# A change to a kernel

A Trainium2 kernel in raw Bass. Each change is traced through the code before it is run; then its result is given, and at the end why.

## The kernel

This version passes the check below. Parts that the changes do not touch are left out, as marked.

~~~python
import concourse.bass as bass
from concourse import mybir
from contextlib import ExitStack
def adaln_ffn_kernel(
    nc: bass.Bass,
    x: bass.AP,
    mlp: bass.AP,
    kernels: bass.AP,
    latents: bass.AP,
    experts: bass.AP,
    up_w: bass.AP,
    down_w: bass.AP,
    affine: bass.AP,
    out: bass.AP,
):
    fp32 = mybir.dt.float32
    f32r = mybir.dt.float32r
    ALU = mybir.AluOpType
    ACT = mybir.ActivationFunctionType
    AX = mybir.AxisListType
    NB, C, HID = x.shape
    K = kernels.shape[0]
    D = mlp.shape[0]
    INT = up_w.shape[1]
    LAT = experts.shape[0]
    NE = latents.shape[1] - LAT
    P = 128
    G = P // C
    NT = NB // G
    TB = 4
    TOK = TB * P
    NBLK = NT // TB
    HC, IC, LC = HID // P, INT // P, LAT // P
    EPS = 1e-5
    GC = 96
    WB = 4
    UPC = INT // 4
    DNC = IC // 4
    UP_BANK = [m % WB for m in range(IC)]
    LAT_BANK = [0, 1]
    GATE_BANK = 2
    MIX_BANK = [3, 0, 2, 3]
    TOP_BANK = 1
    x_v = x.rearrange("(n g) c h -> (g c) n h", g=G)
    out_v = out.rearrange("(n g) c h -> (g c) n h", g=G)
    up_v = up_w.rearrange("(k p) n -> p k n", p=P)
# ... lines 47 to 49 left out
    aggb_dram = nc.dram_tensor("aggb_dram", (NB * C,), fp32).ap()
    ctx = ExitStack()
    with ctx:
        def sb(name, shape, dt=fp32):
            return ctx.enter_context(nc.sbuf_tensor(name, shape, dt))
        def sem(name):
            return ctx.enter_context(nc.semaphore(name))
        up_hi = sb("up_hi", [P, HC, INT], f32r)
        up_lo = sb("up_lo", [P, HC, INT], f32r)
        down_hi = sb("down_hi", [P, IC, HID], f32r)
        down_lo = sb("down_lo", [P, IC, HID], f32r)
# ... lines 61 to 64 left out
        gate_hl = sb("gate_hl", [P, HC, GC], f32r)
        h_hi = sb("h_hi", [P, HC, TOK], f32r)
        h_lo = sb("h_lo", [P, HC, TOK], f32r)
        sq_hi = sb("sq_hi", [P, IC, TOK], f32r)
        sq_lo = sb("sq_lo", [P, IC, TOK], f32r)
# ... lines 70 to 72 left out
        h_full = sb("h_full", [P, 2, TOK])
        relu_sq = sb("relu_sq", [P, 2, TOK])
        y_buf = sb("y_buf", [P, 2, HID])
# ... lines 76 to 78 left out
        x_beta = late[:, 0:TB * HID].rearrange("p (t n) -> p t n", t=TB)
        out_buf = late[:, TB * HID:2 * TB * HID].rearrange("p (t n) -> p t n", t=TB)
        top8 = sb("top8", [P, TB, NE])
        top2 = sb("top2", [P, TB])
        stats = sb("stats", [P, 6])
        mv = sb("mv", [P, 2])
        rstd = sb("rstd", [P, 1])
        agg = sb("agg", [P, NT, C])
        mix = sb("mix", [P, TB, P])
        agg_b = sb("agg_b", [P, NB * C])
        affine_sb = sb("affine_sb", [P, 2, HID])
        gamma_b = affine_sb[:, 0, :]
# ... lines 91 to 95 left out
        expert_T = experts_sb[:, :, 0:LAT]
        fc2_raw = experts_sb[:, :, LAT:LAT + HID]
# ... lines 98 to 106 left out
        bias_sb = kernels_sb[:, C * C:C * C + C]
# ... lines 108 to 111 left out
        att_T = sb("att_T", [K, NB])
# ... lines 113 to 121 left out
        half = sb("half", [P, 1])
        warm = sb("warm", [P, 1])
        ps = ctx.enter_context(nc.psum_tensor("ps", [P, 8, TOK], fp32))
        H1 = ps[:, 4, 64:64 + NB]
        H2 = ps[:, 4, 128:128 + NB]
        LOGIT = ps[0:NB, 4, 192:192 + K]
        ATT_T = ps[0:K, 4, 256:256 + NB]
        AGG_B = ps[:, 5, :]
        AGGB_ROWS = ps[0:NB, 4, 320:320 + C]
        Q = [ps[:, 6, :], ps[:, 7, :]]
        AGG = ps[:, 1, :].rearrange("p (c b) -> p c b", b=NB)
        def agg_src(q, g, tiles):
            return AGG[q * C:(q + 1) * C, :, g:tiles * G:G]
        def agg_part(g, q):
            return agg[g * C:(g + 1) * C, :, q:C:G].rearrange("i n c -> i c n")
        def mix_part(g, q):
            return mix[g * C:(g + 1) * C, :, g * C + q:(g + 1) * C:G].rearrange("i t c -> i c t")
        def shared(t):
            return ps[:, 4 + t % 2, :]
        def routed(t):
            return ps[:, 6 + t % 2, :]
        mlp_loaded = sem("mlp_loaded")
        kernels_loaded = sem("kernels_loaded")
        experts_loaded = sem("experts_loaded")
        x_loaded = sem("x_loaded")
# ... lines 147 to 150 left out
        stored = [sem(f"stored{t}") for t in range(TB)]
        zeroed = sem("zeroed")
        const_ready = sem("const_ready")
        dve_const = sem("dve_const")
# ... lines 155 to 166 left out
        q_done = sem("q_done")
        q_hi_ready = sem("q_hi_ready")
        q_lo_ready = sem("q_lo_ready")
# ... lines 170 to 172 left out
        rows_done = sem("rows_done")
        rows_copied = sem("rows_copied")
# ... lines 175 to 178 left out
        agg_act = sem("agg_act")
        agg_dve = sem("agg_dve")
        up_hi_ready = sem("up_hi_ready")
        up_lo_ready = sem("up_lo_ready")
# ... lines 183 to 190 left out
        h_ready = sem("h_ready")
        h_hi_ready = sem("h_hi_ready")
        h_lo_ready = sem("h_lo_ready")
        up_done = sem("up_done")
        relu_done = sem("relu_done")
# ... lines 196 to 205 left out
        top2_done = sem("top2_done")
        routed_done = sem("routed_done")
        scaled_done = sem("scaled_done")
        shared_done = sem("shared_done")
        y_done = sem("y_done")
        stats_done = sem("stats_done")
        mv_done = sem("mv_done")
        rstd_done = sem("rstd_done")
        gamma_done = sem("gamma_done")
        final_done = sem("final_done")
        xbeta_ready = sem("xbeta_ready")
        def wait_past(eng, semaphore, value):
            if not (isinstance(value, int) and value == 0):
                eng.wait_ge(semaphore, value)
        block = ctx.enter_context(nc.Block())
        @block.sync
        def _(sp):
            sp.dma_start(mlp_sb[:, :], mlp).then_inc(mlp_loaded, 16)
            sp.dma_start(kernels_sb[:, :], kernels).then_inc(kernels_loaded, 16)
            sp.dma_start(experts_sb[:, :, :], experts_v).then_inc(experts_loaded, 16)
            sp.dma_start(x_cur[:, :, :], x_v[:, 0:TB, :]).then_inc(x_loaded, 16)
            for i in range(4):
                sp.dma_start(up_raw[:, :, i * UPC:(i + 1) * UPC],
                             up_v[:, :, i * UPC:(i + 1) * UPC]).then_inc(up_loaded[i], 16)
            sp.wait_ge(rows_copied, 1)
            sp.dma_start(aggb_dram.rearrange("(b o) -> b o", o=C), aggb_rows[:, :]).then_inc(rows_stored, 16)
            sp.dma_start(latents_sb[:, :, :], latents_v).then_inc(latents_loaded, 16)
            sp.dma_start(affine_sb[:, :, :], affine.partition_broadcast(P)).then_inc(affine_loaded, 16)
            sp.wait_ge(rows_stored, 16)
            sp.dma_start(agg_b[:, TOK:], aggb_dram[TOK:].partition_broadcast(P)).then_inc(aggb_loaded, 16)
            sp.wait_ge(up_hi_ready, 4)
            sp.wait_ge(up_lo_ready, 4)
            for i in range(4):
                sp.dma_start(down_raw[:, i * DNC:(i + 1) * DNC, :],
                             down_v[:, i * DNC:(i + 1) * DNC, :]).then_inc(down_loaded[i], 16)
            def load_next_x(b):
                sp.wait_ge(mix_done, HC * (b + 1))
                sp.wait_ge(xbeta_ready, b + 1)
                sp.dma_start(x_cur[:, :, :], x_v[:, bass.ds((b + 1) * TB, TB), :]).then_inc(x_loaded, 16)
            def store_block(b):
                for t in range(TB):
                    sp.wait_ge(final_done, TB * b + t + 1)
                    sp.dma_start(out_v[:, bass.ds(b * TB + t, 1), :],
                                 out_buf[:, t:t + 1, :]).then_inc(stored[t], 16)
            with sp.Fori(0, NBLK - 1) as b:
                load_next_x(b)
                store_block(b)
            store_block(NBLK - 1)
            for t in range(TB):
                sp.wait_ge(stored[t], 16 * NBLK)
        @block.gpsimd
        def _(pool):
            nc.gpsimd.memset(ident[:, :], 0.0).then_inc(zeroed, 1)
            nc.gpsimd.memset(pick[:, :], 0.0).then_inc(zeroed, 1)
            pool.wait_ge(zeroed, 2)
            nc.gpsimd.affine_select(out=ident[:, :], in_=ident[:, :], compare_op=ALU.not_equal, fill=1.0,
                                    base=0, pattern=[[-1, P]], channel_multiplier=1).then_inc(const_ready, 1)
            nc.gpsimd.affine_select(out=pick[:, :], in_=pick[:, :], compare_op=ALU.not_equal, fill=1.0,
                                    base=0, pattern=[[-1, NE]], channel_multiplier=1).then_inc(zeroed, 1)
            pool.wait_ge(zeroed, 3)
            nc.gpsimd.affine_select(out=pick[:, :], in_=pick[:, :], compare_op=ALU.not_equal, fill=1.0,
                                    base=-NE, pattern=[[-1, NE]], channel_multiplier=1).then_inc(const_ready, 1)
            nc.gpsimd.memset(mix[:, :, :], 0.0).then_inc(const_ready, 1)
            nc.gpsimd.memset(half[:, :], -0.5).then_inc(const_ready, 1)
            pool.wait_ge(attT_copied, 1)
            nc.gpsimd.tensor_tensor(
                att_bias.rearrange("k (b o) -> k b o", o=C),
                att_T[:, 0:TOK // C].unsqueeze(2).to_broadcast([K, TOK // C, C]),
                bias_sb.unsqueeze(1).to_broadcast([K, TOK // C, C]), ALU.mult).then_inc(attb_ready, 1)
            pool.wait_ge(fc1_hi_ready, 1)
            nc.gpsimd.tensor_tensor(fc1_lo[:, :, :], fc1_raw, fc1_hi[:, :, :].bitcast(fp32),
                                    ALU.subtract).then_inc(fc1_lo_ready, 1)
            pool.wait_ge(gate_hi_ready, 1)
            nc.gpsimd.tensor_tensor(gate_hl[:, :, NE:2 * NE], gate_raw, gate_hl[:, :, 0:NE].bitcast(fp32),
                                    ALU.subtract).then_inc(gate_lo_ready, 1)
            pool.wait_ge(agg_act, 2 * G)
            pool.wait_ge(agg_dve, 2 * G)
            def next_mix(b):
                pool.wait_ge(mix_done, HC * (b + 1))
                pool.wait_ge(xbeta_ready, b + 1)
                for g in range(G):
                    if g > 0:
                        pool.wait_ge(mix_ready, G * b + g)
                    r = slice(g * C, (g + 1) * C)
                    nc.gpsimd.tensor_copy(mix[r, :, r], agg[r, bass.ds((b + 1) * TB, TB), :]).then_inc(mix_ready, 1)
            def x_plus_beta(b):
                pool.wait_ge(x_loaded, 16 * (b + 1))
                wait_past(pool, final_done, TB * b)
                nc.gpsimd.tensor_tensor(x_beta, x_cur[:, :, :],
                                        beta_b.unsqueeze(1).to_broadcast([P, TB, HID]),
                                        ALU.add).then_inc(xbeta_ready, 1)
            def inverse_deviations(b):
                for t in range(TB):
                    pool.wait_ge(mv_done, 2 * (TB * b + t + 1))
                    nc.gpsimd.tensor_tensor(rstd[:, :], mv[:, 1:2], half[:, :], ALU.pow).then_inc(rstd_done, 1)
            pool.wait_ge(affine_loaded, 16)
            pool.wait_ge(down_hi_ready, 2)
            pool.wait_ge(down_lo_ready, 2)
            def pool_block(b):
                x_plus_beta(b)
                next_mix(b)
                pool.wait_ge(mix_ready, G * (b + 1))
                inverse_deviations(b)
            pool_block(0)
            with pool.Fori(1, NBLK - 1) as b:
                pool_block(b)
            x_plus_beta(NBLK - 1)
            inverse_deviations(NBLK - 1)
        @block.scalar
        def _(act):
            act.wait_ge(dve_const, 1)
            nc.scalar.activation(warm[:, :], warm[:, :], ACT.Gelu).then_inc(warmed, 1)
            act.wait_ge(mlp_loaded, 16)
# ... lines 319 to 326 left out
            nc.scalar.activation(att[:, :], LOGIT, ACT.Exp, bias=neg_max[:, :],
                                 accum_out=exp_sum[:, :]).then_inc(exp_done, 1)
            def split_up(i):
                cols = slice(i * UPC, (i + 1) * UPC)
                act.wait_ge(up_loaded[i], 16)
                nc.scalar.copy(up_hi[:, :, cols], up_raw[:, :, cols]).then_inc(up_hi_ready, 1)
            def q_high(lc):
                act.wait_ge(q_done, lc + 1)
                nc.scalar.copy(q_hi[:, lc, :], Q[lc]).then_inc(q_hi_ready, 1)
            def mix_high(b):
                for c in range(HC):
                    act.wait_ge(h_ready, HC * b + c + 1)
                    nc.scalar.copy(h_hi[:, c, :], h_full[:, c % 2, :]).then_inc(h_hi_ready, 1)
            act.wait_ge(const_ready, 3)
            act.wait_ge(agg_done, 1)
            for q in (0, 1):
                for g in range(G):
                    nc.scalar.copy(mix_part(g, q), agg_src(q, g, TB)).then_inc(mix0_act, 1)
            act.wait_ge(aggb_done, 1)
            nc.scalar.copy(agg_b[:, 0:TOK], AGG_B).then_inc(aggb_copied, 1)
            split_up(0)
            mix_high(0)
            act.wait_ge(rows_done, 1)
            nc.scalar.copy(aggb_rows[:, :], AGGB_ROWS).then_inc(rows_copied, 1)
            split_up(1)
            split_up(2)
            split_up(3)
            for q in (0, 1):
                for g in range(G):
                    nc.scalar.copy(agg_part(g, q), agg_src(q, g, NT)).then_inc(agg_act, 1)
            act.wait_ge(latents_loaded, 16)
            nc.scalar.copy(fc1_hi[:, :, :], fc1_raw).then_inc(fc1_hi_ready, 1)
            act.wait_ge(dve_const, 2)
            nc.scalar.copy(gate_hl[:, :, 0:NE], gate_raw).then_inc(gate_hi_ready, 1)
            def relu_square(b, m):
                act.wait_ge(up_done, IC * b + m + 1)
                wait_past(act, sq_lo_ready, IC * b + max(m - 1, 0))
                nc.scalar.activation(relu_sq[:, m % 2, :], ps[:, UP_BANK[m], :], ACT.Relu).then_inc(relu_done, 1)
                act.wait_ge(relu_done, IC * b + m + 1)
                nc.scalar.activation(relu_sq[:, m % 2, :], relu_sq[:, m % 2, :], ACT.Square).then_inc(square_done, 1)
            def latent_gate(b):
                for lc in range(LC):
                    act.wait_ge(lat_done, LC * b + lc + 1)
                    nc.scalar.copy(lat_hi[:, lc, :], ps[:, LAT_BANK[lc], :]).then_inc(lat_hi_ready, 1)
                act.wait_ge(gate_done, b + 1)
                nc.scalar.copy(gate_sb, ps[0:2 * NE, GATE_BANK, :]).then_inc(gate_copied, 1)
            def scale_routed(b):
                act.wait_ge(top2_done, b + 1)
                for t in range(TB):
                    act.wait_ge(routed_done, TB * b + t + 1)
                    wait_past(act, final_done, TB * b + max(t - 1, 0))
                    nc.scalar.mul(y_buf[:, t % 2, :], routed(t), top2[:, t:t + 1]).then_inc(scaled_done, 1)
            def down_high(i):
                ks = slice(i * DNC, (i + 1) * DNC)
                act.wait_ge(down_loaded[i], 16)
                nc.scalar.copy(down_hi[:, ks, :], down_raw[:, ks, :]).then_inc(down_hi_ready, 1)
            for m in range(IC):
                relu_square(0, m)
                if m in (0, 1):
                    q_high(m)
                if m in (2, 3, 4, 5):
                    down_high(m - 2)
            latent_gate(0)
# ... lines 390 to 402 left out
        def _(dve):
            nc.vector.memset(warm[:, :], 0.0).then_inc(dve_const, 1)
            nc.vector.memset(gate_hl[:, :, :].bitcast(mybir.dt.uint32), 0).then_inc(dve_const, 1)
            nc.vector.memset(ones[:, :], 1.0).then_inc(dve_const, 1)
            dve.wait_ge(logit_done, 1)
            nc.vector.tensor_reduce(neg_max[:, :], LOGIT, AX.X, ALU.max, negate=True).then_inc(max_done, 1)
            dve.wait_ge(exp_done, 1)
            nc.vector.reciprocal(exp_inv[:, :], exp_sum[:, :]).then_inc(inv_done, 1)
            dve.wait_ge(inv_done, 1)
            nc.vector.tensor_scalar(att[:, :], att[:, :], exp_inv[:, :], None, ALU.mult).then_inc(att_done, 1)
            dve.wait_ge(attT_done, 1)
            nc.vector.tensor_copy(att_T[:, :], ATT_T).then_inc(attT_copied, 1)
            def split_up(i):
                cols = slice(i * UPC, (i + 1) * UPC)
                dve.wait_ge(up_hi_ready, i + 1)
                nc.vector.tensor_tensor(up_lo[:, :, cols], up_raw[:, :, cols],
                                        up_hi[:, :, cols].bitcast(fp32), ALU.subtract).then_inc(up_lo_ready, 1)
            def q_low(lc):
                dve.wait_ge(q_hi_ready, lc + 1)
                nc.vector.tensor_tensor(q_lo[:, lc, :], Q[lc], q_hi[:, lc, :].bitcast(fp32),
                                        ALU.subtract).then_inc(q_lo_ready, 1)
            def mix_bias(b, c):
                dve.wait_ge(mix_done, HC * b + c + 1)
                wait_past(dve, h_hi_ready, HC * b + max(c - 1, 0))
                wait_past(dve, h_lo_ready, HC * b + max(c - 1, 0))
                nc.vector.tensor_tensor(h_full[:, c % 2, :], ps[:, MIX_BANK[c], :],
                                        agg_b[:, bass.ds(b * TOK, TOK)], ALU.add).then_inc(h_ready, 1)
            def mix_low(b, c):
                dve.wait_ge(h_hi_ready, HC * b + c + 1)
                nc.vector.tensor_tensor(h_lo[:, c, :], h_full[:, c % 2, :], h_hi[:, c, :].bitcast(fp32),
                                        ALU.subtract).then_inc(h_lo_ready, 1)
            dve.wait_ge(const_ready, 3)
            dve.wait_ge(agg_done, 1)
            for q in (2, 3):
                for g in range(G):
                    nc.vector.tensor_copy(mix_part(g, q), agg_src(q, g, TB)).then_inc(mix0_dve, 1)
            dve.wait_ge(aggb_copied, 1)
            mix_bias(0, 0)
            mix_bias(0, 1)
            split_up(0)
            mix_low(0, 0)
            mix_bias(0, 2)
            mix_low(0, 1)
            mix_bias(0, 3)
            mix_low(0, 2)
            mix_low(0, 3)
            split_up(1)
            split_up(2)
            split_up(3)
            for q in (2, 3):
                for g in range(G):
                    nc.vector.tensor_copy(agg_part(g, q), agg_src(q, g, NT)).then_inc(agg_dve, 1)
            def split_square(b, m):
                dve.wait_ge(square_done, IC * b + m + 1)
                nc.vector.tensor_copy(sq_hi[:, m, :], relu_sq[:, m % 2, :]).then_inc(sq_hi_ready, 1)
                dve.wait_ge(sq_hi_ready, IC * b + m + 1)
                nc.vector.tensor_tensor(sq_lo[:, m, :], relu_sq[:, m % 2, :], sq_hi[:, m, :].bitcast(fp32),
                                        ALU.subtract).then_inc(sq_lo_ready, 1)
            def latent_low(b):
                for lc in range(LC):
                    dve.wait_ge(lat_hi_ready, LC * b + lc + 1)
                    nc.vector.tensor_tensor(lat_lo[:, lc, :], ps[:, LAT_BANK[lc], :],
                                            lat_hi[:, lc, :].bitcast(fp32), ALU.subtract).then_inc(lat_lo_ready, 1)
            def top_two(b):
                dve.wait_ge(gate_lo_ready, 1)
                dve.wait_ge(logits_done, b + 1)
                for t in range(TB):
                    nc.vector.max(out=top8[:, t, :], in_=ps[:, TOP_BANK, t * NE:(t + 1) * NE]).then_inc(top8_done, 1)
                dve.wait_ge(top8_done, TB * (b + 1))
                nc.vector.tensor_tensor(top2[:, :], top8[:, :, 0], top8[:, :, 1], ALU.add).then_inc(top2_done, 1)
            def normalise(b, t):
                n = TB * b + t + 1
                y = y_buf[:, t % 2, :]
                dve.wait_ge(scaled_done, n)
                dve.wait_ge(shared_done, n)
                nc.vector.tensor_tensor(y, shared(t), y, ALU.add).then_inc(y_done, 1)
                dve.wait_ge(y_done, n)
                nc.vector.bn_stats(out=stats[:, :], in_=y).then_inc(stats_done, 1)
                dve.wait_ge(affine_loaded, 16)
                dve.wait_ge(stats_done, n)
                nc.vector.bn_aggr(out=mv[:, :], in_=stats[:, :]).then_inc(mv_done, 1)
                dve.wait_ge(mv_done, 2 * n - 1)
                nc.vector.tensor_scalar(mv[:, 1:2], mv[:, 1:2], EPS, None, ALU.add).then_inc(mv_done, 1)
                nc.vector.scalar_tensor_tensor(out=y, in0=y, scalar=mv[:, 0:1], in1=gamma_b,
                                               op0=ALU.subtract, op1=ALU.mult).then_inc(gamma_done, 1)
                dve.wait_ge(gamma_done, n)
                dve.wait_ge(rstd_done, n)
                dve.wait_ge(xbeta_ready, b + 1)
                wait_past(dve, stored[t], 16 * b)
                nc.vector.scalar_tensor_tensor(out=out_buf[:, t, :], in0=y, scalar=rstd[:, :],
                                               in1=x_beta[:, t, :], op0=ALU.mult,
                                               op1=ALU.add).then_inc(final_done, 1)
            def down_low(i):
                ks = slice(i * DNC, (i + 1) * DNC)
                dve.wait_ge(down_hi_ready, i + 1)
                nc.vector.tensor_tensor(down_lo[:, ks, :], down_raw[:, ks, :], down_hi[:, ks, :].bitcast(fp32),
                                        ALU.subtract).then_inc(down_lo_ready, 1)
            for m in range(IC):
                split_square(0, m)
                if m in (0, 1):
                    q_low(m)
                if m in (2, 3, 4, 5):
                    down_low(m - 2)
            latent_low(0)
# ... lines 507 to 534 left out
                split_square(NBLK - 1, m)
            latent_low(NBLK - 1)
            top_two(NBLK - 1)
            for t in range(TB):
                normalise(NBLK - 1, t)
        @block.tensor
        def _(pe):
            pe.wait_ge(mlp_loaded, 16)
            nc.tensor.matmul(H1, w0_sb, cond_T, start=True, stop=True).then_inc(h1_done, 1)
            pe.wait_ge(gelu_done, 1)
            nc.tensor.matmul(H2, w1_sb, hid1[:, :], start=True, stop=True).then_inc(h2_done, 1)
            pe.wait_ge(kernels_loaded, 16)
            pe.wait_ge(dve_const, 3)
            pe.wait_ge(gelu_done, 2)
            nc.tensor.matmul(LOGIT, hid2[:, :], w2_sb, start=True, stop=False)
            nc.tensor.matmul(LOGIT, ones[0:1, 0:NB], b2_sb, start=False, stop=True).then_inc(logit_done, 1)
            def fold_expert(lc):
                for m in range(LC):
                    last = nc.tensor.matmul(Q[lc], expert_T[:, m, lc * P:(lc + 1) * P], fc2_raw[:, m, :],
                                            start=(m == 0), stop=(m == LC - 1))
                last.then_inc(q_done, 1)
            pe.wait_ge(const_ready, 1)
            pe.wait_ge(att_done, 1)
            nc.tensor.transpose(ATT_T, att[:, :], ident[0:NB, 0:NB]).then_inc(attT_done, 1)
            pe.wait_ge(attT_copied, 1)
            for c in range(C // G):
                last = nc.tensor.matmul(AGG[:, c, :], weight_sb[:, c * P:(c + 1) * P], att_T[:, :],
                                        start=True, stop=True)
            last.then_inc(agg_done, 1)
            pe.wait_ge(attb_ready, 1)
            nc.tensor.matmul(AGG_B, ones[:, :], att_bias, start=True, stop=True).then_inc(aggb_done, 1)
            nc.tensor.matmul(AGGB_ROWS, att_T[:, :], bias_sb, start=True, stop=True).then_inc(rows_done, 1)
            def mix_chunk(b, c):
                for t in range(TB):
                    last = nc.tensor.matmul(ps[:, MIX_BANK[c], t * P:(t + 1) * P],
                                            x_cur[:, t, c * P:(c + 1) * P], mix[:, t, :], start=True, stop=True)
                last.then_inc(mix_done, 1)
            pe.wait_ge(x_loaded, 16)
            pe.wait_ge(mix0_act, 2 * G)
            pe.wait_ge(mix0_dve, 2 * G)
            mix_chunk(0, 0)
            mix_chunk(0, 1)
            mix_chunk(0, 2)
            pe.wait_ge(h_ready, 1)
            mix_chunk(0, 3)
            pe.wait_ge(experts_loaded, 16)
            fold_expert(0)
            fold_expert(1)
            def three_products(dst, a_hi, a_lo, b_hi, b_lo, first, last):
                nc.tensor.matmul(dst, a_hi, b_hi, start=first, stop=False)
                nc.tensor.matmul(dst, a_hi, b_lo, start=False, stop=False)
                return nc.tensor.matmul(dst, a_lo, b_hi, start=False, stop=last)
            def up_product(b, first_block=False):
                for m in range(IC):
                    cols = slice(m * P, (m + 1) * P)
                    if first_block and m % 2 == 0:
                        pe.wait_ge(up_lo_ready, m * P // UPC + 1)
                    if m == 1:
                        wait_past(pe, top2_done, b)
                        if first_block:
                            pe.wait_ge(agg_act, 2 * G)
                            pe.wait_ge(agg_dve, 2 * G)
                    if m >= WB:
                        pe.wait_ge(relu_done, IC * b + m - WB + 1)
                    for c in range(HC):
                        if m == 0:
                            pe.wait_ge(h_hi_ready, HC * b + c + 1)
                            pe.wait_ge(h_lo_ready, HC * b + c + 1)
                        last = three_products(ps[:, UP_BANK[m], :], up_hi[:, c, cols], up_lo[:, c, cols],
                                              h_hi[:, c, :], h_lo[:, c, :], c == 0, c == HC - 1)
                    last.then_inc(up_done, 1)
            def latent_product(b):
                for lc in range(LC):
                    cols = slice(lc * P, (lc + 1) * P)
                    pe.wait_ge(relu_done, IC * b + WB + lc + 1)
                    for c in range(HC):
                        last = three_products(ps[:, LAT_BANK[lc], :], fc1_hi[:, c, cols], fc1_lo[:, c, cols],
                                              h_hi[:, c, :], h_lo[:, c, :], c == 0, c == HC - 1)
                    last.then_inc(lat_done, 1)
            def gate_product(b):
                pe.wait_ge(relu_done, IC * b + WB + LC + 1)
                for c in range(HC):
                    nc.tensor.matmul(ps[0:GC, GATE_BANK, :], gate_hl[:, c, :], h_hi[:, c, :],
                                     start=(c == 0), stop=False)
                    last = nc.tensor.matmul(ps[0:GC, GATE_BANK, :], gate_hl[:, c, :], h_lo[:, c, :],
                                            start=False, stop=(c == HC - 1))
                last.then_inc(gate_done, 1)
            def logits_to_rows(b):
                pe.wait_ge(lat_lo_ready, LC * b + 2)
                pe.wait_ge(gate_copied, b + 1)
                for t in range(TB):
                    last = nc.tensor.matmul(ps[:, TOP_BANK, t * NE:(t + 1) * NE],
                                            gate_sb[:, t * P:(t + 1) * P], pick[:, :],
                                            start=True, stop=True)
                last.then_inc(logits_done, 1)
            def down_product(b, first_block=False):
                for t in range(TB):
                    rows = slice(t * P, (t + 1) * P)
                    wait_past(pe, y_done, TB * b + max(t - 1, 0))
                    for lc in range(LC):
                        if t == 0:
                            pe.wait_ge(lat_hi_ready, LC * b + lc + 1)
                            pe.wait_ge(lat_lo_ready, LC * b + lc + 1)
                        last = three_products(routed(t), lat_hi[:, lc, rows], lat_lo[:, lc, rows],
                                              q_hi[:, lc, :], q_lo[:, lc, :], lc == 0, lc == LC - 1)
                    last.then_inc(routed_done, 1)
                    for m in range(IC):
                        if t == 0:
                            if first_block and m % DNC == 0:
                                pe.wait_ge(down_lo_ready, m // DNC + 1)
                            pe.wait_ge(sq_lo_ready, IC * b + m + 1)
                        last = three_products(shared(t), sq_hi[:, m, rows], sq_lo[:, m, rows],
                                              down_hi[:, m, :], down_lo[:, m, :], m == 0, m == IC - 1)
                    last.then_inc(shared_done, 1)
            def block_of(b, first_block=False, last_block=False):
                up_product(b, first_block)
                if first_block:
                    pe.wait_ge(fc1_lo_ready, 1)
                latent_product(b)
                if first_block:
                    pe.wait_ge(gate_lo_ready, 1)
                gate_product(b)
                if last_block:
                    logits_to_rows(b)
                else:
                    pe.wait_ge(x_loaded, 16 * (b + 2))
                    pe.wait_ge(mix_ready, G * (b + 1))
                    pe.wait_ge(relu_done, IC * (b + 1))
                    mix_chunk(b + 1, 0)
                    pe.wait_ge(lat_lo_ready, LC * b + 1)
                    mix_chunk(b + 1, 1)
                    logits_to_rows(b)
                    mix_chunk(b + 1, 2)
                    pe.wait_ge(h_ready, HC * (b + 1) + 1)
                    mix_chunk(b + 1, 3)
                down_product(b, first_block)
            block_of(0, first_block=True)
            with pe.Fori(1, NBLK - 1) as b:
                block_of(b)
            block_of(NBLK - 1, last_block=True)
_OUTS = [((64, 32, 512), 'float32')]
def kernel(x, cond_128, L0_cond_W0, L0_cond_b0, L0_cond_W1, L0_cond_b1, L0_cond_W2, L0_cond_b2, L0_cond_weight,
# ... lines 677 to 700 left out
    for name, value in ins.items():
        v = _np.ascontiguousarray(value)
        arrays[f"in_{name}_dram"] = v
        args.append(nc.dram_tensor(f"in_{name}_dram", v.shape, _mybir.dt.from_np(v.dtype), kind="ExternalInput").ap())
    for i, (shape, dtype) in enumerate(_OUTS):
        dt = _mybir.dt.from_np(_np.dtype(dtype))
        args.append(nc.dram_tensor(f"out_{i}_dram", shape, dt, kind="ExternalOutput").ap())
# ... lines 708 to 712 left out
~~~

## The check

Each version is built for the chip and then run in the instruction-level simulator with its race detector on. The run must end, and the outputs must be finite and agree with the reference within bounds. A version can fail by a data race, a semaphore race, a deadlock, NaN or inf, wrong values, a read of memory that it has not written, or a refusal by the build. The simulator fills memory that was never written with NaN and refuses most reads of bytes that still belong to an earlier tile.

## Change 1, to the kernel above

~~~diff
--- before.py
+++ after.py
@@ -40,6 +40,7 @@
     LAT_BANK = [0, 1]
     GATE_BANK = 2
     MIX_BANK = [3, 0, 2, 3]
+    MIX0_BANK = [6, 7, 4, 6]
     TOP_BANK = 1
     x_v = x.rearrange("(n g) c h -> (g c) n h", g=G)
     out_v = out.rearrange("(n g) c h -> (g c) n h", g=G)
@@ -81,6 +82,7 @@
         top8 = sb("top8", [P, TB, NE])
         top2 = sb("top2", [P, TB])
         stats = sb("stats", [P, 6])
+        last_stats = sb("last_stats", [P, 2, 6])
         mv = sb("mv", [P, 2])
         rstd = sb("rstd", [P, 1])
         agg = sb("agg", [P, NT, C])
@@ -126,10 +128,11 @@
         H2 = ps[:, 4, 128:128 + NB]
         LOGIT = ps[0:NB, 4, 192:192 + K]
         ATT_T = ps[0:K, 4, 256:256 + NB]
-        AGG_B = ps[:, 5, :]
-        AGGB_ROWS = ps[0:NB, 4, 320:320 + C]
+        IDLE = ps[0:GC, 0, 0:2 * GC]
+        AGG_B = ps[:, 1, :]
+        AGGB_ROWS = ps[0:NB, 3, 0:C]
         Q = [ps[:, 6, :], ps[:, 7, :]]
-        AGG = ps[:, 1, :].rearrange("p (c b) -> p c b", b=NB)
+        AGG = ps[:, 5, :].rearrange("p (c b) -> p c b", b=NB)
         def agg_src(q, g, tiles):
             return AGG[q * C:(q + 1) * C, :, g:tiles * G:G]
         def agg_part(g, q):
@@ -242,17 +245,22 @@
                 sp.wait_ge(mix_done, HC * (b + 1))
                 sp.wait_ge(xbeta_ready, b + 1)
                 sp.dma_start(x_cur[:, :, :], x_v[:, bass.ds((b + 1) * TB, TB), :]).then_inc(x_loaded, 16)
-            def store_block(b):
-                for t in range(TB):
+            def store_block(b, tiles=TB):
+                for t in range(tiles):
                     sp.wait_ge(final_done, TB * b + t + 1)
                     sp.dma_start(out_v[:, bass.ds(b * TB + t, 1), :],
                                  out_buf[:, t:t + 1, :]).then_inc(stored[t], 16)
             with sp.Fori(0, NBLK - 1) as b:
                 load_next_x(b)
                 store_block(b)
-            store_block(NBLK - 1)
-            for t in range(TB):
+            store_block(NBLK - 1, TB - 1)
+            for half in (0, 1):
+                cols = slice(half * HID // 2, (half + 1) * HID // 2)
+                sp.wait_ge(final_done, NT + half)
+                sp.dma_start(out_v[:, NT - 1:NT, cols], out_buf[:, TB - 1:TB, cols]).then_inc(stored[TB - 1], 16)
+            for t in range(TB - 1):
                 sp.wait_ge(stored[t], 16 * NBLK)
+            sp.wait_ge(stored[TB - 1], 16 * (NBLK + 1))
         @block.gpsimd
         def _(pool):
             nc.gpsimd.memset(ident[:, :], 0.0).then_inc(zeroed, 1)
@@ -333,10 +341,12 @@
             def q_high(lc):
                 act.wait_ge(q_done, lc + 1)
                 nc.scalar.copy(q_hi[:, lc, :], Q[lc]).then_inc(q_hi_ready, 1)
-            def mix_high(b):
-                for c in range(HC):
+            def mix_high(b, chunks=range(HC)):
+                for c in chunks:
                     act.wait_ge(h_ready, HC * b + c + 1)
                     nc.scalar.copy(h_hi[:, c, :], h_full[:, c % 2, :]).then_inc(h_hi_ready, 1)
+            q_high(0)
+            split_up(0)
             act.wait_ge(const_ready, 3)
             act.wait_ge(agg_done, 1)
             for q in (0, 1):
@@ -344,11 +354,11 @@
                     nc.scalar.copy(mix_part(g, q), agg_src(q, g, TB)).then_inc(mix0_act, 1)
             act.wait_ge(aggb_done, 1)
             nc.scalar.copy(agg_b[:, 0:TOK], AGG_B).then_inc(aggb_copied, 1)
-            split_up(0)
-            mix_high(0)
             act.wait_ge(rows_done, 1)
             nc.scalar.copy(aggb_rows[:, :], AGGB_ROWS).then_inc(rows_copied, 1)
+            mix_high(0, [0])
             split_up(1)
+            mix_high(0, [1, 2, 3])
             split_up(2)
             split_up(3)
             for q in (0, 1):
@@ -382,8 +392,8 @@
                 nc.scalar.copy(down_hi[:, ks, :], down_raw[:, ks, :]).then_inc(down_hi_ready, 1)
             for m in range(IC):
                 relu_square(0, m)
-                if m in (0, 1):
-                    q_high(m)
+                if m == 1:
+                    q_high(1)
                 if m in (2, 3, 4, 5):
                     down_high(m - 2)
             latent_gate(0)
@@ -423,30 +433,32 @@
                                         ALU.subtract).then_inc(q_lo_ready, 1)
             def mix_bias(b, c):
                 dve.wait_ge(mix_done, HC * b + c + 1)
+                bank = MIX0_BANK[c] if isinstance(b, int) and b == 0 else MIX_BANK[c]
                 wait_past(dve, h_hi_ready, HC * b + max(c - 1, 0))
                 wait_past(dve, h_lo_ready, HC * b + max(c - 1, 0))
-                nc.vector.tensor_tensor(h_full[:, c % 2, :], ps[:, MIX_BANK[c], :],
+                nc.vector.tensor_tensor(h_full[:, c % 2, :], ps[:, bank, :],
                                         agg_b[:, bass.ds(b * TOK, TOK)], ALU.add).then_inc(h_ready, 1)
             def mix_low(b, c):
                 dve.wait_ge(h_hi_ready, HC * b + c + 1)
                 nc.vector.tensor_tensor(h_lo[:, c, :], h_full[:, c % 2, :], h_hi[:, c, :].bitcast(fp32),
                                         ALU.subtract).then_inc(h_lo_ready, 1)
+            q_low(0)
             dve.wait_ge(const_ready, 3)
             dve.wait_ge(agg_done, 1)
             for q in (2, 3):
                 for g in range(G):
                     nc.vector.tensor_copy(mix_part(g, q), agg_src(q, g, TB)).then_inc(mix0_dve, 1)
+            split_up(0)
             dve.wait_ge(aggb_copied, 1)
             mix_bias(0, 0)
+            mix_low(0, 0)
             mix_bias(0, 1)
-            split_up(0)
-            mix_low(0, 0)
+            split_up(1)
             mix_bias(0, 2)
             mix_low(0, 1)
             mix_bias(0, 3)
             mix_low(0, 2)
             mix_low(0, 3)
-            split_up(1)
             split_up(2)
             split_up(3)
             for q in (2, 3):
@@ -492,6 +504,31 @@
                 nc.vector.scalar_tensor_tensor(out=out_buf[:, t, :], in0=y, scalar=rstd[:, :],
                                                in1=x_beta[:, t, :], op0=ALU.mult,
                                                op1=ALU.add).then_inc(final_done, 1)
+            def normalise_last():
+                b, t = NBLK - 1, TB - 1
+                n = NT
+                y = y_buf[:, t % 2, :]
+                halves = [slice(0, HID // 2), slice(HID // 2, HID)]
+                dve.wait_ge(scaled_done, n)
+                for i, cols in enumerate(halves):
+                    dve.wait_ge(shared_done, n + i)
+                    nc.vector.tensor_tensor(y[:, cols], shared(t)[:, cols], y[:, cols], ALU.add).then_inc(y_done, 1)
+                    dve.wait_ge(y_done, n + i)
+                    nc.vector.bn_stats(out=last_stats[:, i, :], in_=y[:, cols]).then_inc(stats_done, 1)
+                dve.wait_ge(stats_done, n + 1)
+                nc.vector.bn_aggr(out=mv[:, :], in_=last_stats[:, :, :]).then_inc(mv_done, 1)
+                dve.wait_ge(mv_done, 2 * n - 1)
+                nc.vector.tensor_scalar(mv[:, 1:2], mv[:, 1:2], EPS, None, ALU.add).then_inc(mv_done, 1)
+                nc.vector.scalar_tensor_tensor(out=y, in0=y, scalar=mv[:, 0:1], in1=gamma_b,
+                                               op0=ALU.subtract, op1=ALU.mult).then_inc(gamma_done, 1)
+                dve.wait_ge(gamma_done, n)
+                dve.wait_ge(rstd_done, n)
+                dve.wait_ge(xbeta_ready, b + 1)
+                dve.wait_ge(stored[t], 16 * b)
+                for cols in halves:
+                    nc.vector.scalar_tensor_tensor(out=out_buf[:, t, cols], in0=y[:, cols], scalar=rstd[:, :],
+                                                   in1=x_beta[:, t, cols], op0=ALU.mult,
+                                                   op1=ALU.add).then_inc(final_done, 1)
             def down_low(i):
                 ks = slice(i * DNC, (i + 1) * DNC)
                 dve.wait_ge(down_hi_ready, i + 1)
@@ -499,8 +536,8 @@
                                         ALU.subtract).then_inc(down_lo_ready, 1)
             for m in range(IC):
                 split_square(0, m)
-                if m in (0, 1):
-                    q_low(m)
+                if m == 1:
+                    q_low(1)
                 if m in (2, 3, 4, 5):
                     down_low(m - 2)
             latent_low(0)
@@ -535,73 +572,100 @@
                 split_square(NBLK - 1, m)
             latent_low(NBLK - 1)
             top_two(NBLK - 1)
-            for t in range(TB):
+            for t in range(TB - 1):
                 normalise(NBLK - 1, t)
+            normalise_last()
         @block.tensor
         def _(pe):
+            def stay_warm(n):
+                for i in range(n):
+                    nc.tensor.matmul(IDLE, gate_hl[:, 0, :], gate_hl[:, 1:3, :], start=True, stop=True)
+            def fold_expert(lc, half):
+                cols = slice(half * HID // 2, (half + 1) * HID // 2)
+                for m in range(LC):
+                    last = nc.tensor.matmul(Q[lc][:, cols], expert_T[:, m, lc * P:(lc + 1) * P],
+                                            fc2_raw[:, m, cols], start=(m == 0), stop=(m == LC - 1))
+                return last
+            pe.wait_ge(dve_const, 3)
+            stay_warm(11)
             pe.wait_ge(mlp_loaded, 16)
             nc.tensor.matmul(H1, w0_sb, cond_T, start=True, stop=True).then_inc(h1_done, 1)
+            stay_warm(4)
             pe.wait_ge(gelu_done, 1)
             nc.tensor.matmul(H2, w1_sb, hid1[:, :], start=True, stop=True).then_inc(h2_done, 1)
+            stay_warm(6)
             pe.wait_ge(kernels_loaded, 16)
-            pe.wait_ge(dve_const, 3)
             pe.wait_ge(gelu_done, 2)
             nc.tensor.matmul(LOGIT, hid2[:, :], w2_sb, start=True, stop=False)
             nc.tensor.matmul(LOGIT, ones[0:1, 0:NB], b2_sb, start=False, stop=True).then_inc(logit_done, 1)
-            def fold_expert(lc):
-                for m in range(LC):
-                    last = nc.tensor.matmul(Q[lc], expert_T[:, m, lc * P:(lc + 1) * P], fc2_raw[:, m, :],
-                                            start=(m == 0), stop=(m == LC - 1))
-                last.then_inc(q_done, 1)
+            pe.wait_ge(experts_loaded, 16)
+            fold_expert(0, 0)
             pe.wait_ge(const_ready, 1)
             pe.wait_ge(att_done, 1)
             nc.tensor.transpose(ATT_T, att[:, :], ident[0:NB, 0:NB]).then_inc(attT_done, 1)
+            fold_expert(0, 1).then_inc(q_done, 1)
             pe.wait_ge(attT_copied, 1)
             for c in range(C // G):
                 last = nc.tensor.matmul(AGG[:, c, :], weight_sb[:, c * P:(c + 1) * P], att_T[:, :],
                                         start=True, stop=True)
             last.then_inc(agg_done, 1)
+            nc.tensor.matmul(AGGB_ROWS, att_T[:, :], bias_sb, start=True, stop=True).then_inc(rows_done, 1)
             pe.wait_ge(attb_ready, 1)
             nc.tensor.matmul(AGG_B, ones[:, :], att_bias, start=True, stop=True).then_inc(aggb_done, 1)
-            nc.tensor.matmul(AGGB_ROWS, att_T[:, :], bias_sb, start=True, stop=True).then_inc(rows_done, 1)
-            def mix_chunk(b, c):
+            def mix_chunk(b, c, bank):
                 for t in range(TB):
-                    last = nc.tensor.matmul(ps[:, MIX_BANK[c], t * P:(t + 1) * P],
+                    last = nc.tensor.matmul(ps[:, bank, t * P:(t + 1) * P],
                                             x_cur[:, t, c * P:(c + 1) * P], mix[:, t, :], start=True, stop=True)
                 last.then_inc(mix_done, 1)
+            pe.wait_ge(q_lo_ready, 1)
             pe.wait_ge(x_loaded, 16)
             pe.wait_ge(mix0_act, 2 * G)
             pe.wait_ge(mix0_dve, 2 * G)
-            mix_chunk(0, 0)
-            mix_chunk(0, 1)
-            mix_chunk(0, 2)
-            pe.wait_ge(h_ready, 1)
-            mix_chunk(0, 3)
-            pe.wait_ge(experts_loaded, 16)
-            fold_expert(0)
-            fold_expert(1)
+            mix_chunk(0, 0, MIX0_BANK[0])
+            mix_chunk(0, 1, MIX0_BANK[1])
+            mix_chunk(0, 2, MIX0_BANK[2])
             def three_products(dst, a_hi, a_lo, b_hi, b_lo, first, last):
                 nc.tensor.matmul(dst, a_hi, b_hi, start=first, stop=False)
                 nc.tensor.matmul(dst, a_hi, b_lo, start=False, stop=False)
                 return nc.tensor.matmul(dst, a_lo, b_hi, start=False, stop=last)
-            def up_product(b, first_block=False):
+            def up_chunk(m, c):
+                cols = slice(m * P, (m + 1) * P)
+                return three_products(ps[:, UP_BANK[m], :], up_hi[:, c, cols], up_lo[:, c, cols],
+                                      h_hi[:, c, :], h_lo[:, c, :], c == 0, c == HC - 1)
+            def up_first_block():
+                for c in range(HC):
+                    pe.wait_ge(h_hi_ready, c + 1)
+                    pe.wait_ge(h_lo_ready, c + 1)
+                    for m in range(WB):
+                        if c == 0:
+                            pe.wait_ge(up_lo_ready, m * P // UPC + 1)
+                        if c == 0 and m == 3:
+                            pe.wait_ge(rows_copied, 1)
+                        last = up_chunk(m, c)
+                        if c == HC - 1:
+                            last.then_inc(up_done, 1)
+                    if c == 0:
+                        mix_chunk(0, 3, MIX0_BANK[3])
+                for half in (0, 1):
+                    last = fold_expert(1, half)
+                last.then_inc(q_done, 1)
+                for m in range(WB, IC):
+                    pe.wait_ge(up_lo_ready, m * P // UPC + 1)
+                    pe.wait_ge(relu_done, m - WB + 1)
+                    for c in range(HC):
+                        last = up_chunk(m, c)
+                    last.then_inc(up_done, 1)
+            def up_product(b):
                 for m in range(IC):
-                    cols = slice(m * P, (m + 1) * P)
-                    if first_block and m % 2 == 0:
-                        pe.wait_ge(up_lo_ready, m * P // UPC + 1)
                     if m == 1:
-                        wait_past(pe, top2_done, b)
-                        if first_block:
-                            pe.wait_ge(agg_act, 2 * G)
-                            pe.wait_ge(agg_dve, 2 * G)
+                        pe.wait_ge(top2_done, b)
                     if m >= WB:
                         pe.wait_ge(relu_done, IC * b + m - WB + 1)
                     for c in range(HC):
                         if m == 0:
                             pe.wait_ge(h_hi_ready, HC * b + c + 1)
                             pe.wait_ge(h_lo_ready, HC * b + c + 1)
-                        last = three_products(ps[:, UP_BANK[m], :], up_hi[:, c, cols], up_lo[:, c, cols],
-                                              h_hi[:, c, :], h_lo[:, c, :], c == 0, c == HC - 1)
+                        last = up_chunk(m, c)
                     last.then_inc(up_done, 1)
             def latent_product(b):
                 for lc in range(LC):
@@ -627,7 +691,7 @@
                                             gate_sb[:, t * P:(t + 1) * P], pick[:, :],
                                             start=True, stop=True)
                 last.then_inc(logits_done, 1)
-            def down_product(b, first_block=False):
+            def down_product(b, first_block=False, last_block=False):
                 for t in range(TB):
                     rows = slice(t * P, (t + 1) * P)
                     wait_past(pe, y_done, TB * b + max(t - 1, 0))
@@ -638,6 +702,20 @@
                         last = three_products(routed(t), lat_hi[:, lc, rows], lat_lo[:, lc, rows],
                                               q_hi[:, lc, :], q_lo[:, lc, :], lc == 0, lc == LC - 1)
                     last.then_inc(routed_done, 1)
+                    if last_block and t == 0:
+                        logits_to_rows(b)
+                    if first_block and t == 1:
+                        pe.wait_ge(agg_act, 2 * G)
+                        pe.wait_ge(agg_dve, 2 * G)
+                    if last_block and t == TB - 1:
+                        for half in (0, 1):
+                            cols = slice(half * HID // 2, (half + 1) * HID // 2)
+                            for m in range(IC):
+                                last = three_products(shared(t)[:, cols], sq_hi[:, m, rows], sq_lo[:, m, rows],
+                                                      down_hi[:, m, cols], down_lo[:, m, cols],
+                                                      m == 0, m == IC - 1)
+                            last.then_inc(shared_done, 1)
+                        continue
                     for m in range(IC):
                         if t == 0:
                             if first_block and m % DNC == 0:
@@ -647,27 +725,27 @@
                                               down_hi[:, m, :], down_lo[:, m, :], m == 0, m == IC - 1)
                     last.then_inc(shared_done, 1)
             def block_of(b, first_block=False, last_block=False):
-                up_product(b, first_block)
                 if first_block:
+                    up_first_block()
                     pe.wait_ge(fc1_lo_ready, 1)
+                else:
+                    up_product(b)
                 latent_product(b)
                 if first_block:
                     pe.wait_ge(gate_lo_ready, 1)
                 gate_product(b)
-                if last_block:
-                    logits_to_rows(b)
-                else:
+                if not last_block:
                     pe.wait_ge(x_loaded, 16 * (b + 2))
                     pe.wait_ge(mix_ready, G * (b + 1))
                     pe.wait_ge(relu_done, IC * (b + 1))
-                    mix_chunk(b + 1, 0)
+                    mix_chunk(b + 1, 0, MIX_BANK[0])
                     pe.wait_ge(lat_lo_ready, LC * b + 1)
-                    mix_chunk(b + 1, 1)
+                    mix_chunk(b + 1, 1, MIX_BANK[1])
                     logits_to_rows(b)
-                    mix_chunk(b + 1, 2)
+                    mix_chunk(b + 1, 2, MIX_BANK[2])
                     pe.wait_ge(h_ready, HC * (b + 1) + 1)
-                    mix_chunk(b + 1, 3)
-                down_product(b, first_block)
+                    mix_chunk(b + 1, 3, MIX_BANK[3])
+                down_product(b, first_block, last_block)
             block_of(0, first_block=True)
             with pe.Fori(1, NBLK - 1) as b:
                 block_of(b)
~~~

### Trace

1. Hunks in diff order.
- New `MIX0_BANK = [6, 7, 4, 6]`; new SBUF tile `last_stats` of 48 bytes per partition.
- PSUM: `IDLE` in bank 0, `AGG_B` bank 5 to 1, `AGGB_ROWS` bank 4 to 3, `AGG` bank 1 to 5.
- sp: the last tile is stored in two column halves; `stored[3]` ends at `16 * (NBLK + 1)`.
- act: `q_high(0)` and `split_up(0)` come earlier, and `mix_high` is split by chunk.
- dve: `q_low(0)` comes earlier, split_up/mix_low are reordered, `mix_bias` takes a bank, and `normalise_last` is new.
- pe: `stay_warm`, `fold_expert` by halves, `up_first_block`, moved agg waits, moved last `logits_to_rows`, and halves for the last `shared`.

2. Sizes. The output shape gives NB=64, C=32, HID=512, so G=4, NT=16, NBLK=4, HC=4. The old test `m % 2 == 0` with `m * P // UPC + 1` fits UPC=256, INT=1024, IC=8. LC=2, from `q_high` at m 0 and 1.

3. `stay_warm`: who writes gate_hl before it is read? PE waits `dve_const` 3, and the zeroing memset is the second increment, so the operand is zeros. The stationary operand is 128x96 and the moving one 128x(2x96)=192 columns into `IDLE` of 96x192, under 512. Act later writes gate_hl, but only after `agg_done`, which PE issues after all the warm matmuls. Nobody reads bank 0 before PE itself restarts it in `up_chunk(0, 0)`. Closed.

4. Bank 4 early on. H2 follows `gelu_done` 1 and LOGIT follows `gelu_done` 2. ATT_T follows `att_done`, which follows the max and Exp reads. `mix_chunk(0, 2, 4)` follows `attT_copied`. `AGGB_ROWS` no longer lives there. `shared(0)` comes after `h_hi_ready` 4, hence after the bank 4 read of `mix_bias(0, 2)`.

5. Bank 6. `fold_expert(0, 0)` writes columns 0-255. Its successor's start clears the bank's bits but not its data, as the Trainium skill's PSUM page states, and the first half is already complete. One `q_done` follows both. Act copies Q[0], dve subtracts it, and PE waits `q_lo_ready` 1 before `mix_chunk(0, 0, 6)`. Chunk 3 reuses bank 6 after `h_hi_ready` 1, which implies `h_ready` 1, so the reader is finished. Bank 7: chunk 1 is read before `h_hi_ready` 2, and `fold_expert(1, ...)` runs after `h_hi_ready` 4. Closed.

6. Banks 1, 3 and 5. Bank 1 is overwritten by up m=1 after `h_hi_ready` 1. Act gives that after the AGG_B copy, and dve's `h_ready` also waits `aggb_copied`. Bank 3 is overwritten at m=3 after `rows_copied`. AGG in bank 5 is next written by `shared(1)`, behind `agg_act` and `agg_dve` at 2*G=8. Act and dve read AGG from partitions 0-63 and 64-127, so in different quadrants.

7. Could the first block deadlock?
- Act: q_high(0), split_up(0), mix copies, AGG_B, rows, mix_high 0, split_up(1), mix_high 1-3.
- Dve: q_low(0), mix copies, split_up(0), bias 0, low 0, bias 1, split_up(1), bias 2, low 1, bias 3.
- PE after three mix chunks: c=0 needs h_hi 1, h_lo 1, up_lo 1 for m 0-1 and up_lo 2 for m 2-3. Dve supplies up_lo 2 before it needs `mix_done` 4. Chunk 3 then gives 4, releasing bias 3.
- Later m=4..7 need up_lo 3,3,4,4 and relu_done 1..4. Act's `q_high(1)` at m=1 needs q_done 2, which PE raises before m=4.
The chain moves. Four accumulations are open at once, but in banks 0-3, one each.

8. Does sp now load latents or store rows too soon? `rows_done` now precedes `aggb_done` on PE, but act waits `aggb_done` before the rows copy, so `rows_copied` implies both. The layout of latents_sb is in left-out lines and cannot be checked. The readers of mlp_sb and kernels_sb in the printed code are finished by that point.

9. Loop counts. `top2_done` at b=1..3 is unchanged. In the last block `logits_to_rows` follows routed(0); it waits `lat_lo_ready` 8 and `gate_copied` 4, neither of which needs the top-two result. Act waits `top2_done` 4 before scaling, and PE waits `y_done` 13 only at t=2. No cycle.

10. Counts in `normalise_last`, n=16. Before it `shared_done` is 15; PE raises 16 and 17, and dve waits `n + i`. `y_done` and `stats_done` go to 17. `mv_done` goes 30, 31, 32; the wait is 31 and pool waits 32. `final_done` reaches 17, and sp waits 16 and 17. `stored[3]` is 48 at dve's wait, and its final 80 needs both half stores. bn_aggr takes two six-value records of 256 elements each, equal counts. `half` in sp and pe is local to those functions, so pool's `half[:, :]` still names the tile. All agree.

11. The PSUM side of those halves. For t=3 `shared(t)` is `ps[:, 4 + t % 2, :]`, bank 5. PE does:
`last = three_products(shared(t)[:, cols], ...)` for m 0..7, then `last.then_inc(shared_done, 1)`, then at once the same for columns 256-511. Dve does `dve.wait_ge(shared_done, n + i)` and then reads `shared(t)[:, cols]`. With i=0 it needs only 16 and reads bank 5, columns 0-255, all partitions.
Question: does anything hold PE's second 24 matmuls until that read ends? Between the halves PE has no wait. Its last wait is `y_done` 14 at the start of t=3. Dve's first half add raises `y_done` 16, which PE never awaits. Nor does dve wait for 17 before its first read. `scaled_done` 16 depends only on routed(3) and older tiles, so it does not cover the second half.

12. Do disjoint columns excuse it? The Trainium skill's PSUM page says the hazard goes by bank and 32-partition quadrant, not address: a TensorE write and a VectorE access there collide even on disjoint columns, without arbitration. Here both touch all four quadrants of bank 5. At about 107 ns or more per 256-column matmul, the 24 of them last roughly 2.6 us, so a dve that has finished t=2 reads squarely inside them. If dve is late the accesses may miss in time, but no edge orders them.

13. Other halves: `fold_expert` exposes no half to a reader. The half stores read SBUF only, behind `final_done`. Dve's half-1 read follows 17, after all PE writes. No second fault of this kind.

14. Weighing. The early bank shuffle, order and counts hold. The one open access pair is PE's second-half write to bank 5 against dve's first-half read of bank 5 in the last tile. The forecast is a PSUM bank conflict reported as a data race. The remaining doubt is whether the detector judges by bank or only by bytes; if only by bytes, the version would pass.

Verdict before the run: it fails with a data race (chance of passing: 30 in 100).

### Result

The version failed with a data race.

~~~text
PsumBankConflict: PSUM bank conflict (core 0): DVE READ(ps) and the earlier PE WRITE(ps) both use PSUM bank 5, partitions 0-31, and nothing orders them: the earlier instruction is PE instruction #1135 and engine DVE is only synchronized with PE instructions through #1116.
Prior Instruction I-2166 :  PE Matmult out=[dt.float32@ps_set+2816:[[4096, 128], [1, 256]]] in=[dt.float32r@down_hi_set+3328:[[4096, 128], [1, 256]], dt.float32r@sq_hi_set+3456:[[4096, 128], [1, 128]]] start_tensor_calc=False stop_tensor_calc=False tile_size=(128, 128) tile_position=(0, 0) 
Current Instruction I-1087 : DVE TensorTensor wait:S[shared_done]>=16 out=[dt.float32@y_buf_set+512:[[1024, 128], [1, 256]]] in=[dt.float32@ps_set+2560:[[4096, 128], [1, 256]], dt.float32@y_buf_set+512:[[1024, 128], [1, 256]]] op=AluOpType.add  update:S[y_done]++1
~~~

## Trying a fix

Step 11 found it: the PE write at `ps_set+2816` is the second half of `shared(3)`, and the DVE read at `ps_set+2560`, behind `shared_done` 16, is the first. Both lie in bank 5. The halves need separate banks, which keeps the overlap that a PE wait would remove.

~~~diff
--- before.py
+++ after.py
@@ -144,4 +144,5 @@
         def routed(t):
             return ps[:, 6 + t % 2, :]
+        LAST_SHARED = [ps[:, 5, 0:HID // 2], ps[:, 0, HID // 2:HID]]
         mlp_loaded = sem("mlp_loaded")
         kernels_loaded = sem("kernels_loaded")
@@ -513,5 +514,5 @@
                 for i, cols in enumerate(halves):
                     dve.wait_ge(shared_done, n + i)
-                    nc.vector.tensor_tensor(y[:, cols], shared(t)[:, cols], y[:, cols], ALU.add).then_inc(y_done, 1)
+                    nc.vector.tensor_tensor(y[:, cols], LAST_SHARED[i], y[:, cols], ALU.add).then_inc(y_done, 1)
                     dve.wait_ge(y_done, n + i)
                     nc.vector.bn_stats(out=last_stats[:, i, :], in_=y[:, cols]).then_inc(stats_done, 1)
@@ -712,5 +713,5 @@
                             cols = slice(half * HID // 2, (half + 1) * HID // 2)
                             for m in range(IC):
-                                last = three_products(shared(t)[:, cols], sq_hi[:, m, rows], sq_lo[:, m, rows],
+                                last = three_products(LAST_SHARED[half], sq_hi[:, m, rows], sq_lo[:, m, rows],
                                                       down_hi[:, m, cols], down_lo[:, m, cols],
                                                       m == 0, m == IC - 1)
~~~

PE now writes the second half into bank 0 while DVE reads bank 5. The new risk is an unfinished reader of bank 0: its last use is the latent product, and PE waits `lat_lo_ready` 8, which follows both the scalar copy and the DVE subtraction. The last block has no later mix chunk. DVE reads bank 0 only after `shared_done` 17. No count or PSUM total changes; a hidden fault in the final halves is the remaining doubt. Chance of passing: 90 in 100.

The patched version passed the check.

The run confirms that separate banks remove the reported conflict and that the final halves hid no other fault the check reports; the patched version was not run on a chip. The patch cures the fault. It adds no wait and keeps the overlap of DVE's first half with PE's second. It gives up only bank 5 as the home of the second half. The early bank moves were not tested alone. That `lat_lo_ready` 8 stands for the last block, and that nothing else still reads bank 0 then, rests in part on the left-out scalar and DVE lines.

## Why change 1 failed

The deciding rule is in the Trainium skill's PSUM page: two engines collide by bank and 32-partition quadrant, even on disjoint columns. In the starting kernel one increment followed all of `shared(t)`, so DVE's read came after every write of the tile. A chip would be harmed if the accesses overlap: the page says collisions raise `PSUM_COLLISION` and readers mostly get wrong data.

The trace in hindsight. The forecast was right. Step 11 decided it by finding no PE wait between the halves, and step 12 supplied the bank rule. Step 2 inferred IC=8 from the wait arithmetic, because the shape was not printed; the message's 4096-element row of `down_hi` (8 × 512) confirms it. Step 8 left the layout of `latents_sb` open as left out. The result settles step 14's doubt: the detector does judge by bank, since the two column ranges are disjoint. The patched version, which keeps the early bank moves and the counts, supports steps 3 to 10 in the simulator only.

To carry over. When one PSUM accumulation is split so that a reader starts on its first part early, check which bank and quadrants the later matmuls write, not only which columns, and whether any wait, on either engine, orders those writes and that read.
